# Attention scores with stacked split halves: new query and key layouts, a copy between partition halves, and a two-product score matmul

A Trainium2 kernel in raw Bass, reviewed for correctness before it was run.

## The reference

~~~python
import numpy as np
import jax
import jax.numpy as jnp
def _softmax(x, axis=-1):
    return jax.nn.softmax(x, axis=axis)
def _gelu(x):
    return jax.nn.gelu(x, approximate=True)
def _silu(x):
    return jax.nn.silu(x)
def _sigmoid(x):
    return jax.nn.sigmoid(x)
def _layernorm(x, axis=-1, eps=1e-5):
    m = jnp.mean(x, axis=axis, keepdims=True)
    v = jnp.var(x, axis=axis, keepdims=True)
    return (x - m) / jnp.sqrt(v + eps)
def _scatter_add(tgt, idx, src, axis=0):
    return tgt.at[idx].add(src)
def _segment_sum(src, seg, n):
    return jax.ops.segment_sum(src, seg, n)
kernel_name = 'mk_adj_preln_d2_adj_512_b2dbd4'
def setup_inputs(seed: int = 0):
    np.random.seed(seed)
    _w = jnp.asarray
    def _rec_inputs():
        import jax
        import jax.numpy as jnp
        _gk = jax.random.key(seed)
        x = -0.0002928 + 1 * jax.random.normal(jax.random.fold_in(_gk, 1), (64, 256, 512), jnp.float32)
        _w = (1.0 + jnp.arange(256, dtype=jnp.float32)) ** -0.5
        _w = _w / _w.mean()
        _pij = jnp.clip(0.03125 * _w[:, None] * _w[None, :], 0.0, 1.0)
        _a = jax.random.uniform(jax.random.fold_in(_gk, 2), (256, 256)) < _pij
        _af = _a.astype(jnp.float32)
        adj = _af
        return x, adj
    x, adj = _rec_inputs()
    def _L0_gnn_setup():
        import jax, jax.numpy as jnp
        import numpy as np
        B, N, D, H = (4, 2048, 512, 8)
        HD = D // H
        key = jax.random.key(seed)
        ks = jax.random.split(key, 10)
        x = jax.random.normal(ks[0], (B, N, D), dtype=jnp.float32)
        adj = (jax.random.uniform(ks[1], (N, N)) < 0.1).astype(jnp.float32)
        s = 1.0 / np.sqrt(D)
        Wq = jax.random.normal(ks[2], (D, D), dtype=jnp.float32) * s
        Wk = jax.random.normal(ks[3], (D, D), dtype=jnp.float32) * s
        Wv = jax.random.normal(ks[4], (D, D), dtype=jnp.float32) * s
        Wo = jax.random.normal(ks[5], (D, D), dtype=jnp.float32) * s
        bq = jnp.zeros((D,), jnp.float32)
        bk = jnp.zeros((D,), jnp.float32)
        bv = jnp.zeros((D,), jnp.float32)
        bo = jnp.zeros((D,), jnp.float32)
        return {'x': x, 'adj': adj, 'Wq': Wq, 'bq': bq, 'Wk': Wk, 'bk': bk, 'Wv': Wv, 'bv': bv, 'Wo': Wo, 'bo': bo}
    _L0_gnn_all = _L0_gnn_setup()
    _L0_gnn_in = {k: v for k, v in _L0_gnn_all.items() if k in ('Wq', 'bq', 'Wk', 'bk', 'Wv', 'bv', 'Wo', 'bo', )}
    del _L0_gnn_all
    def _L1_gnn_setup():
        import jax, jax.numpy as jnp
        import numpy as np
        B, N, D, O = (8, 4096, 512, 512)
        key = jax.random.key(seed)
        k1, k2, k3, k4 = jax.random.split(key, 4)
        x = jax.random.normal(k1, (B, N, D), dtype=jnp.float32)
        adj = jax.random.uniform(k2, (N, N), dtype=jnp.float32)
        weight = jax.random.normal(k3, (D, O), dtype=jnp.float32) * 0.02
        bias = jax.random.normal(k4, (O,), dtype=jnp.float32) * 0.02
        return {'x': x, 'adj': adj, 'weight': weight, 'bias': bias}
    _L1_gnn_all = _L1_gnn_setup()
    _L1_gnn_in = {k: v for k, v in _L1_gnn_all.items() if k in ('weight', 'bias', )}
    del _L1_gnn_all
    return {
        "x": x,
        "adj": adj,
        "L0_gnn_Wq": _L0_gnn_in["Wq"],
        "L0_gnn_bq": _L0_gnn_in["bq"],
        "L0_gnn_Wk": _L0_gnn_in["Wk"],
        "L0_gnn_bk": _L0_gnn_in["bk"],
        "L0_gnn_Wv": _L0_gnn_in["Wv"],
        "L0_gnn_bv": _L0_gnn_in["bv"],
        "L0_gnn_Wo": _L0_gnn_in["Wo"],
        "L0_gnn_bo": _L0_gnn_in["bo"],
        "L1_gnn_weight": _L1_gnn_in["weight"],
        "L1_gnn_bias": _L1_gnn_in["bias"],
    }
def reference(x, adj, L0_gnn_Wq, L0_gnn_bq, L0_gnn_Wk, L0_gnn_bk, L0_gnn_Wv, L0_gnn_bv, L0_gnn_Wo, L0_gnn_bo, L1_gnn_weight, L1_gnn_bias):
    import jax
    import jax.numpy as jnp
    def _L0_gnn_ref(x, adj, Wq, bq, Wk, bk, Wv, bv, Wo, bo):
        import jax, jax.numpy as jnp
        import numpy as np
        B, N, D, H = (4, 2048, 512, 8)
        HD = D // H
        b, n, d = x.shape
        q = (x @ Wq + bq).reshape(b, n, H, HD)
        k = (x @ Wk + bk).reshape(b, n, H, HD)
        v = (x @ Wv + bv).reshape(b, n, H, HD)
        scores = jnp.einsum('bqhd,bkhd->bhqk', q, k) / jnp.sqrt(jnp.float32(HD))
        scores = scores + (1.0 - adj)[None, None, :, :] * -1000000000.0
        attn = jax.nn.softmax(scores, axis=-1)
        out = jnp.einsum('bhqk,bkhd->bqhd', attn, v).reshape(b, n, d)
        return out @ Wo + bo
    def _L1_gnn_ref(x, adj, weight, bias):
        import jax, jax.numpy as jnp
        import numpy as np
        B, N, D, O = (8, 4096, 512, 512)
        y = jnp.einsum('nm,bmd->bnd', adj, x)
        out = jnp.einsum('bnd,do->bno', y, weight) + bias
        return out
    h = jnp.maximum(_layernorm(x, axis=-1), 0.0)
    x = x + _L0_gnn_ref(h, adj, L0_gnn_Wq, L0_gnn_bq, L0_gnn_Wk, L0_gnn_bk, L0_gnn_Wv, L0_gnn_bv, L0_gnn_Wo, L0_gnn_bo)
    h = jnp.maximum(_layernorm(x, axis=-1), 0.0)
    x = x + _L1_gnn_ref(h, adj, L1_gnn_weight, L1_gnn_bias)
    return x
_drawn_inputs = setup_inputs
def setup_inputs(seed=0):
    import zlib
    import numpy as np
    out = dict(_drawn_inputs(seed))
    spreads = {'L0_gnn_bq': (0.0, 0.8),
     'L0_gnn_bk': (0.0, 0.8),
     'L0_gnn_bv': (0.0, 0.1),
     'L0_gnn_bo': (0.0, 0.1)}
    factors = {'L1_gnn_bias': 7.348}
    for name, (base, spread) in spreads.items():
        noise = np.random.default_rng([zlib.crc32(name.encode()), seed]).standard_normal(out[name].shape)
        drawn = base * np.exp(spread * noise) if base else spread * noise
        out[name] = jnp.asarray(drawn.astype(out[name].dtype))
    for name, factor in factors.items():
        out[name] = (out[name] * factor).astype(out[name].dtype)
    return out
~~~

## The kernel before

This version passed the check below.

~~~python
from contextlib import ExitStack
import concourse.bass as bass
from concourse import mybir
F32 = mybir.dt.float32
F32R = mybir.dt.float32r
ALU = mybir.AluOpType
ACT = mybir.ActivationFunctionType
P = 128
EPS = 1e-5
MASK = 1e9
HUGE = 3.0e38
def adjacency_layers(nc, x, adj, Wq, bq, Wk, bk, Wv, bv, Wo, bo, W1, b1, out):
    NB, N, D = x.shape
    H = 8
    HD = D // H
    NT = N // P
    DC = D // P
    PAIRS = H // 2
    RING = 4
    SCALE = 1.0 / HD ** 0.5
    assert HD * 2 == P and PAIRS == DC and N * 2 == D and SCALE == 0.125
    FIRST, END = 2, NB - 2
    assert (END - FIRST) % RING == 0
    FILLS = [
        (0, "qk", 0), (0, "v", 0), (0, "v", 1),
        (1, "qk", 0), (1, "wo", 0), (1, "wo", 1),
        (2, "qk", 0), (2, "w1", 0), (2, "ht", 0), (2, "ht", 1),
        (3, "w1", 1), (3, "qk", 0), (3, "y", 0), (3, "y", 1),
    ]
    LATE = [(2, "ht", 1)]
    LAG = {"v": 0, "wo": 1, "ht": -1, "w1": 2, "y": 1}
    BANKS = 3
    def exists(batch):
        return not isinstance(batch, int) or 0 <= batch < NB
    def pair_exists(g):
        return not isinstance(g, int) or 0 <= g < NB * PAIRS
    def fill_count(i, f):
        slot, kind, part = FILLS[f]
        if kind == "qk":
            g = i * PAIRS + (slot + 1)
            return g + 1 if pair_exists(g) else None
        n = i - LAG[kind]
        return n * 2 + (part + 1) if exists(n) else None
    def fills_of(i, slot, late=False):
        return [f for f, fill in enumerate(FILLS)
                if fill[0] == slot and (fill in LATE) == late and fill_count(i, f) is not None]
    def bank_user_before(i, f):
        bank, k, t = f % BANKS, f, i
        while True:
            k -= 1
            if k < 0:
                k, t = len(FILLS) - 1, t - 1
                if isinstance(t, int) and t < -1:
                    return None
            if k % BANKS == bank and fill_count(t, k) is not None:
                return FILLS[k][1], fill_count(t, k)
    def times(eng, step):
        for i in range(-1, FIRST):
            step(i, i % RING)
        with eng.Fori(0, (END - FIRST) // RING) as m:
            for j in range(RING):
                step(m * RING + (FIRST + j), (FIRST + j) % RING)
        for i in range(END, NB + 2):
            step(i, i % RING)
    with ExitStack() as ctx:
        def sb(name, shape, dt=F32):
            return ctx.enter_context(nc.sbuf_tensor(name, shape, dt))
        def sem(name):
            return ctx.enter_context(nc.semaphore(name))
        def split_pair(name, shape):
            return sb(name + "_hi", shape, F32R), sb(name + "_lo", shape, F32R)
        wq, wk, wv, wo, w1 = (split_pair(n, [P, DC, D]) for n in ("wq", "wk", "wv", "wo", "w1"))
        adjT = split_pair("adjT", [P, NT, N])
        mask = sb("mask", [P, NT, N])
        cbias = sb("cbias", [P, D])
        obias = sb("obias", [P, D])
        ident = sb("ident", [P, P])
        stage = sb("stage", [P, 2, DC, D])
        bias_rows = sb("bias_rows", [3 * DC, P])
        bias_cols = sb("bias_cols", [P, 3 * DC])
        bqs = sb("bqs", [P, DC])
        ones = sb("ones", [1, P])
        nhalf, eps = sb("nhalf", [P, NT]), sb("eps", [P, NT])
        xr = sb("xr", [P, RING, NT, D])
        h = sb("h", [P, NT, D])
        hT = split_pair("hT", [P, DC, N])
        qT = split_pair("qT", [P, 2, N])
        kT = split_pair("kT", [P, 2, N])
        v = sb("v", [P, 2, NT, H, 2, HD], F32R)
        logit = sb("logit", [P, 2, NT, N])
        adjn = logit[:, 0, :, :]
        low = sb("low", [P, 2 * NT])
        prob = sb("prob", [P, 2, NT, N])
        b1_row = prob[0:1, 0, :, :].rearrange("p a b -> p (a b)")
        total = sb("total", [P, 2 * NT])
        rtotal = sb("rtotal", [P, 2 * NT])
        pT = split_pair("pT", [P, 2, NT, N])
        oT = split_pair("oT", [P, DC, N])
        omain, orest = sb("omain", [P, N]), sb("orest", [P, N])
        z = sb("z", [P, NT, D])
        bvb = z[:, 0, :].rearrange("p (c n) -> p c n", c=DC)
        bo_row = z[0:1, 1, :]
        h2 = split_pair("h2", [P, NT, D])
        yT = split_pair("yT", [P, DC, N])
        st1 = sb("st1", [P, NT, 6]); mv1 = sb("mv1", [P, NT, 2]); rs1 = sb("rs1", [P, NT]); ve1 = sb("ve1", [P, NT])
        st2 = sb("st2", [P, NT, 6]); mv2 = sb("mv2", [P, NT, 2]); rs2 = sb("rs2", [P, NT]); ve2 = sb("ve2", [P, NT])
        def bank(name):
            return ctx.enter_context(nc.psum_tensor(name, [P, 512], F32))
        dense = [bank(f"dense{b}") for b in range(BANKS)]
        score = [bank(f"score{e}") for e in range(2)]
        probT = [bank(f"probT{e}") for e in range(2)]
        attn = bank("attn")
        x_loaded = [sem(f"x_loaded{r}") for r in range(RING)]
        x_stored = [sem(f"x_stored{r}") for r in range(RING)]
        w_loaded = [sem(f"w_loaded{n}") for n in range(5)]
        adj_loaded, bias_loaded = sem("adj_loaded"), sem("bias_loaded")
        ident_ready, ones_ready, powers_ready = sem("ident_ready"), sem("ones_ready"), sem("powers_ready")
        w_hi, w_lo = sem("w_hi"), sem("w_lo")
        adj_turned, adj_hi, adj_lo = sem("adj_turned"), sem("adj_hi"), sem("adj_lo")
        mask_ready, bias_ready = sem("mask_ready"), sem("bias_ready")
        bias_turned, bias_cols_ready = sem("bias_turned"), sem("bias_cols_ready")
        bias_filled, cbias_ready = sem("bias_filled"), sem("cbias_ready")
        KINDS = ("qk", "v", "wo", "ht", "w1", "y")
        filled = {k: sem(f"{k}_filled") for k in KINDS}
        hi_done = {k: sem(f"{k}_hi_done") for k in ("qk", "v", "ht", "y")}
        drained = {k: sem(f"{k}_drained") for k in KINDS}
        score_filled, logit_ready, exp_done = sem("score_filled"), sem("logit_ready"), sem("exp_done")
        rtotal_ready, prob_ready = sem("rtotal_ready"), sem("prob_ready")
        probT_filled, pT_hi_done, pT_ready = sem("probT_filled"), sem("pT_hi_done"), sem("pT_ready")
        attn_filled, orest_ready, omain_ready = sem("attn_filled"), sem("orest_ready"), sem("omain_ready")
        oT_hi_done, oT_ready = sem("oT_hi_done"), sem("oT_ready")
        stats1, mv1_ready, rs1_ready, h_ready, xc_ready = (sem(n) for n in ("stats1", "mv1_ready", "rs1_ready", "h_ready", "xc_ready"))
        stats2, mv2_ready, rs2_ready, z_ready, xb_ready = (sem(n) for n in ("stats2", "mv2_ready", "rs2_ready", "z_ready", "xb_ready"))
        var1_ready, var2_ready = sem("var1_ready"), sem("var2_ready")
        h2_hi_done, h2_ready = sem("h2_hi_done"), sem("h2_ready")
        staged = [stage[:, 0, :, :], stage[:, 1, :, :],
                  xr[:, 2:4, :, :].rearrange("p a b d -> p (a b) d"), stage[:, 0, :, :], stage[:, 1, :, :]]
        def f32(ap):
            return ap.bitcast(F32)
        WEIGHTS = [(wq, Wq, -SCALE), (wk, Wk, 1.0), (wv, Wv, 1.0), (wo, Wo, 1.0), (w1, W1, 1.0)]
        block = ctx.enter_context(nc.Block())
        @block.sync
        def _(sp):
            def load_x(b, r):
                sp.dma_start(xr[:, r, :, :], x[b].rearrange("(t p) d -> p t d", p=P)).then_inc(x_loaded[r], 16)
            def load_w(n):
                sp.dma_start(staged[n], WEIGHTS[n][1].rearrange("(c p) n -> p c n", p=P)).then_inc(w_loaded[n], 16)
            load_x(0, 0)
            load_w(0)
            load_w(1)
            sp.dma_start(adjn[:, :, :], adj.rearrange("(t p) m -> p t m", p=P)).then_inc(adj_loaded, 16)
            load_w(2)
            load_x(1, 1)
            for n in (3, 4):
                sp.wait_ge(w_lo, n - 2)
                load_w(n)
            sp.wait_ge(w_lo, 3)
            load_x(2, 2)
            load_x(3, 3)
            def step(i, r):
                if exists(i - 2):
                    sp.wait_ge(drained["w1"], (i - 2) * NT + NT)
                    s = (r - 2) % RING
                    sp.dma_start(out[i - 2].rearrange("(t p) d -> p t d", p=P), xr[:, s, :, :]).then_inc(x_stored[s], 16)
                    if exists(i + 2):
                        sp.wait_ge(x_stored[s], (i - 2) * 4 + (16 - 4 * s))
                        load_x(i + 2, s)
            times(sp, step)
            for s in range(RING):
                sp.wait_ge(x_stored[s], 16 * (NB // RING))
        @block.gpsimd
        def _(pool):
            for n, b in enumerate((bq, bk, bv)):
                pool.dma_start(bias_rows[n * DC:(n + 1) * DC, :], b.rearrange("(c p) -> c p", p=P)).then_inc(bias_loaded, 16)
            pool.dma_start(bo_row, bo.rearrange("(a n) -> a n", a=1)).then_inc(bias_loaded, 16)
            pool.dma_start(b1_row, b1.rearrange("(a n) -> a n", a=1)).then_inc(bias_loaded, 16)
            pool.memset(nhalf[:, :], -0.5).then_inc(powers_ready, 1)
            pool.memset(eps[:, :], EPS).then_inc(powers_ready, 1)
            pool.memset(ident[:, :], 0.0).then_inc(ident_ready, 1)
            pool.memset(ones[:, :], 1.0).then_inc(ones_ready, 1)
            pool.wait_ge(ident_ready, 1)
            pool.affine_select(out=ident[:, :], in_=ident[:, :], compare_op=ALU.not_equal, fill=1.0,
                               base=0, pattern=[[-1, P]], channel_multiplier=1).then_inc(ident_ready, 1)
            pool.wait_ge(powers_ready, 2)
            def norm_scale(mv, mv_ready, ve, var_ready, rs, rs_ready, n):
                pool.wait_ge(mv_ready, (n + 1) * NT)
                pool.tensor_tensor(ve[:, :], mv[:, :, 1], eps[:, :], ALU.add).then_inc(var_ready, 1)
                pool.wait_ge(var_ready, n + 1)
                pool.tensor_tensor(rs[:, :], ve[:, :], nhalf[:, :], ALU.pow).then_inc(rs_ready, 1)
            def step(i, r):
                for c in range(PAIRS):
                    g = i * PAIRS + c
                    if pair_exists(g - 2):
                        pool.wait_ge(oT_hi_done, g - 1)
                        co = (c - 2) % PAIRS
                        pool.tensor_tensor(oT[1][:, co, :], omain[:, :], f32(oT[0][:, co, :]), ALU.subtract).then_inc(oT_ready, 1)
                    if c == 2 and exists(i - 1):
                        norm_scale(mv2, mv2_ready, ve2, var2_ready, rs2, rs2_ready, i - 1)
                    if pair_exists(g):
                        for e in range(2):
                            if e == 0:
                                pool.wait_ge(rtotal_ready, g + 1)
                            pool.tensor_tensor(
                                prob[:, e, :, :], prob[:, e, :, :],
                                rtotal[:, e * NT:(e + 1) * NT].unsqueeze(2).to_broadcast((P, NT, N)),
                                ALU.mult).then_inc(prob_ready, 1)
                    if c == 0 and exists(i + 1):
                        norm_scale(mv1, mv1_ready, ve1, var1_ready, rs1, rs1_ready, i + 1)
                    if c == 0 and exists(i - 1):
                        pool.wait_ge(h_ready, i * NT)
                        if isinstance(i, int) and i == 1:
                            pool.wait_ge(cbias_ready, 2)
                        s = (r - 1) % RING
                        for t in range(NT):
                            pool.tensor_tensor(xr[:, s, t, :], xr[:, s, t, :], cbias[:, :], ALU.add).then_inc(xc_ready, 1)
                    if c == 2 and exists(i - 1):
                        pool.wait_ge(z_ready, i * NT)
                        s = (r - 1) % RING
                        for t in range(NT):
                            pool.tensor_tensor(xr[:, s, t, :], xr[:, s, t, :], obias[:, :], ALU.add).then_inc(xb_ready, 1)
            times(pool, step)
        @block.scalar
        def _(act):
            def weight_hi(n):
                w, _, scale = WEIGHTS[n]
                act.wait_ge(w_loaded[n], 16)
                act.activation(w[0][:, :, :], staged[n], ACT.Copy, scale=scale).then_inc(w_hi, 1)
            def setup(i, c):
                if (i, c) == (-1, 3):
                    weight_hi(0)
                    weight_hi(1)
                    act.wait_ge(bias_ready, 1)
                if (i, c) == (0, 0):
                    act.wait_ge(adj_turned, 1)
                    act.activation(adjT[0][:, :, :].rearrange("p a b -> p (a b)"), score[0][:, :], ACT.Copy).then_inc(adj_hi, 1)
                    weight_hi(2)
                if (i, c) == (1, 0):
                    weight_hi(3)
                if (i, c) == (1, 1):
                    weight_hi(4)
            def hi_of_fill(i, r, f):
                slot, kind, part = FILLS[f]
                if kind not in hi_done:
                    return
                acc = dense[f % BANKS]
                count = fill_count(i, f)
                act.wait_ge(filled[kind], count)
                if kind == "qk":
                    c, ring = (slot + 1) % PAIRS, (slot + 1) % 2
                    act.activation(qT[0][:, ring, :], acc[:, 0:N], ACT.Identity, bias=bqs[:, c:c + 1])
                    act.activation(kT[0][:, ring, :], acc[:, N:2 * N], ACT.Identity,
                                   bias=bias_cols[:, DC + c:DC + c + 1]).then_inc(hi_done[kind], 1)
                elif kind == "v":
                    act.activation(v[:, r % 2, part, :, 0, :], acc[:, :].rearrange("p (h d) -> p h d", h=H), ACT.Copy).then_inc(hi_done[kind], 1)
                elif kind == "ht":
                    act.activation(hT[0][:, 2 * part:2 * part + 2, :].rearrange("p a b -> p (a b)"), acc[:, :],
                                   ACT.Relu).then_inc(hi_done[kind], 1)
                elif kind == "y":
                    act.activation(yT[0][:, 2 * part:2 * part + 2, :].rearrange("p a b -> p (a b)"), acc[:, :],
                                   ACT.Copy).then_inc(hi_done[kind], 1)
            def step(i, r):
                for c in range(PAIRS):
                    g = i * PAIRS + c
                    if isinstance(i, int):
                        setup(i, c)
                    if pair_exists(g - 1):
                        for e in range(2):
                            act.wait_ge(probT_filled, (g - 1) * 2 + (e + 1))
                            act.activation(pT[0][:, e, :, :].rearrange("p a b -> p (a b)"), probT[e][:, :],
                                           ACT.Copy).then_inc(pT_hi_done, 1)
                    if pair_exists(g - 2):
                        act.wait_ge(omain_ready, (g - 1) * 2)
                        act.activation(oT[0][:, (c - 2) % PAIRS, :], omain[:, :], ACT.Copy).then_inc(oT_hi_done, 1)
                    if pair_exists(g):
                        for e in range(2):
                            for t in range(NT):
                                k = e * NT + t
                                act.wait_ge(logit_ready, g * 2 * NT + (k + 1))
                                act.activation(prob[:, e, t, :], logit[:, e, t, :], ACT.Exp, bias=low[:, k:k + 1],
                                               scale=-1.0, accum_out=total[:, k:k + 1]).then_inc(exp_done, 1)
                    for f in fills_of(i, c):
                        hi_of_fill(i, r, f)
                    if c == 2 and exists(i - 1):
                        act.wait_ge(z_ready, i * NT)
                        for t in range(NT):
                            act.activation(h2[0][:, t, :], z[:, t, :], ACT.Relu).then_inc(h2_hi_done, 1)
                    if pair_exists(g - 1):
                        act.wait_ge(attn_filled, g)
                        for e in range(2):
                            act.activation(orest[e * HD:(e + 1) * HD, :], attn[HD:P, e * N:(e + 1) * N],
                                           ACT.Copy).then_inc(orest_ready, 1)
                    for f in fills_of(i, c, late=True):
                        hi_of_fill(i, r, f)
            times(act, step)
        @block.vector
        def _(dve):
            def lo(out_lo, acc, hi, inc, op0=ALU.add, scalar=0.0):
                return dve.scalar_tensor_tensor(out=out_lo, in0=acc, scalar=scalar, in1=hi, op0=op0,
                                                op1=ALU.subtract).then_inc(inc, 1)
            def weight_lo(n):
                w, _, scale = WEIGHTS[n]
                dve.wait_ge(w_hi, n + 1)
                dve.scalar_tensor_tensor(out=w[1][:, :, :], in0=staged[n], scalar=scale, in1=f32(w[0][:, :, :]),
                                         op0=ALU.mult, op1=ALU.subtract).then_inc(w_lo, 1)
            def setup(i, c):
                if (i, c) == (-1, 2):
                    dve.wait_ge(bias_turned, 1)
                    dve.tensor_copy(bias_cols[:, :], score[1][:, 0:3 * DC]).then_inc(bias_cols_ready, 1)
                    dve.wait_ge(bias_cols_ready, 1)
                    dve.tensor_scalar(bqs[:, :], bias_cols[:, 0:DC], -SCALE, None, ALU.mult).then_inc(bias_ready, 1)
                    dve.tensor_copy(bvb[:, :, :], bias_cols[:, 2 * DC:3 * DC].unsqueeze(2)
                                    .to_broadcast((P, DC, P))).then_inc(bias_ready, 1)
                    dve.wait_ge(bias_filled, 1)
                    dve.tensor_copy(obias[:, :], dense[1][:, :]).then_inc(cbias_ready, 1)
                if (i, c) == (-1, 3):
                    weight_lo(0)
                    weight_lo(1)
                if (i, c) == (0, 0):
                    dve.wait_ge(adj_loaded, 16)
                    dve.tensor_scalar(mask[:, :, :], adjn[:, :, :], -1.0, 1.0, ALU.mult, ALU.add).then_inc(mask_ready, 1)
                    dve.wait_ge(mask_ready, 1)
                    dve.tensor_scalar(mask[:, :, :], mask[:, :, :], MASK, None, ALU.mult).then_inc(mask_ready, 1)
                    dve.wait_ge(adj_hi, 1)
                    lo(adjT[1][:, :, :].rearrange("p a b -> p (a b)"), score[0][:, :],
                       f32(adjT[0][:, :, :]).rearrange("p a b -> p (a b)"), adj_lo)
                    weight_lo(2)
                if (i, c) == (1, 0):
                    dve.wait_ge(bias_filled, 2)
                    dve.tensor_copy(cbias[:, :], attn[:, :]).then_inc(cbias_ready, 1)
                    weight_lo(3)
                if (i, c) == (1, 1):
                    weight_lo(4)
            def statistics(src, st, stats, n):
                for t in range(NT):
                    dve.bn_stats(st[:, t, :], src[:, t, :]).then_inc(stats, 1)
                dve.wait_ge(stats, (n + 1) * NT)
            def mean_variance(st, mv, mv_ready):
                for t in range(NT):
                    dve.bn_aggr(mv[:, t, :], st[:, t, :]).then_inc(mv_ready, 1)
            def normalise(dst, src, mv, rs, done):
                for t in range(NT):
                    dve.tensor_scalar(dst[:, t, :], src[:, t, :], mv[:, t, 0:1], rs[:, t:t + 1],
                                      ALU.subtract, ALU.mult).then_inc(done, 1)
            def drain_fill(i, r, f):
                slot, kind, part = FILLS[f]
                acc = dense[f % BANKS]
                count = fill_count(i, f)
                if kind in hi_done:
                    dve.wait_ge(hi_done[kind], count)
                else:
                    dve.wait_ge(filled[kind], count)
                if kind == "qk":
                    c, ring = (slot + 1) % PAIRS, (slot + 1) % 2
                    dve.scalar_tensor_tensor(out=qT[1][:, ring, :], in0=acc[:, 0:N], scalar=bqs[:, c:c + 1],
                                             in1=f32(qT[0][:, ring, :]), op0=ALU.add, op1=ALU.subtract)
                    dve.scalar_tensor_tensor(out=kT[1][:, ring, :], in0=acc[:, N:2 * N], scalar=bias_cols[:, DC + c:DC + c + 1],
                                             in1=f32(kT[0][:, ring, :]), op0=ALU.add, op1=ALU.subtract)\
                       .then_inc(drained[kind], 1)
                elif kind == "v":
                    lo(v[:, r % 2, part, :, 1, :], acc[:, :].rearrange("p (h d) -> p h d", h=H),
                       f32(v[:, r % 2, part, :, 0, :]), drained[kind])
                elif kind == "ht":
                    lo(hT[1][:, 2 * part:2 * part + 2, :].rearrange("p a b -> p (a b)"), acc[:, :],
                       f32(hT[0][:, 2 * part:2 * part + 2, :]).rearrange("p a b -> p (a b)"), drained[kind], op0=ALU.max)
                elif kind == "y":
                    lo(yT[1][:, 2 * part:2 * part + 2, :].rearrange("p a b -> p (a b)"), acc[:, :],
                       f32(yT[0][:, 2 * part:2 * part + 2, :]).rearrange("p a b -> p (a b)"), drained[kind])
                elif kind == "wo":
                    s = (r - 1) % RING
                    dve.wait_ge(xc_ready, count)
                    dve.tensor_tensor(xr[:, s, part, :], acc[:, :], xr[:, s, part, :], ALU.add).then_inc(drained[kind], 1)
                elif kind == "w1":
                    s = (r - 2) % RING
                    dve.wait_ge(xb_ready, count)
                    dve.tensor_tensor(xr[:, s, part, :], acc[:, :], xr[:, s, part, :], ALU.add).then_inc(drained[kind], 1)
            def step(i, r):
                for c in range(PAIRS):
                    g = i * PAIRS + c
                    if isinstance(i, int):
                        setup(i, c)
                    if pair_exists(g):
                        dve.wait_ge(mask_ready, 2)
                    if pair_exists(g - 1):
                        for e in range(2):
                            if e == 1 and pair_exists(g):
                                dve.wait_ge(score_filled, g + 1)
                            dve.wait_ge(pT_hi_done, (g - 1) * 2 + (e + 1))
                            lo(pT[1][:, e, :, :].rearrange("p a b -> p (a b)"), probT[e][:, :],
                               f32(pT[0][:, e, :, :]).rearrange("p a b -> p (a b)"), pT_ready)
                    if c == 2 and exists(i - 1):
                        mean_variance(st2, mv2, mv2_ready)
                    if pair_exists(g):
                        if not pair_exists(g - 1):
                            dve.wait_ge(score_filled, g + 1)
                        for e in range(2):
                            for t in range(NT):
                                k = e * NT + t
                                dve.tensor_tensor_reduce(
                                    out=logit[:, e, t, :], in0=score[e][:, t * N:(t + 1) * N], in1=mask[:, t, :],
                                    scale=1.0, scalar=HUGE, op0=ALU.add, op1=ALU.min,
                                    accum_out=low[:, k:k + 1]).then_inc(logit_ready, 1)
                    fills = fills_of(i, c)
                    if pair_exists(g):
                        dve.wait_ge(exp_done, (g + 1) * 2 * NT)
                        dve.reciprocal(rtotal[:, :], total[:, :]).then_inc(rtotal_ready, 1)
                    first = next((k + 1 for k, f in enumerate(fills) if FILLS[f][1] == "qk"), 0)
                    for f in fills[:first]:
                        drain_fill(i, r, f)
                    if c == 0 and exists(i + 1):
                        n, s = i + 1, (r + 1) % RING
                        dve.wait_ge(x_loaded[s], n * 4 + (16 - 4 * s))
                        statistics(xr[:, s, :, :], st1, stats1, n)
                    if c == 1 and exists(i + 1):
                        s = (r + 1) % RING
                        dve.wait_ge(rs1_ready, i + 2)
                        normalise(h, xr[:, s, :, :], mv1, rs1, h_ready)
                    if c == 2 and exists(i - 1):
                        s = (r - 1) % RING
                        dve.wait_ge(rs2_ready, i)
                        normalise(z, xr[:, s, :, :], mv2, rs2, z_ready)
                    for f in fills[first:]:
                        drain_fill(i, r, f)
                    if c == 0 and exists(i + 1):
                        mean_variance(st1, mv1, mv1_ready)
                    if c == 2 and exists(i - 1):
                        for t in range(NT):
                            dve.wait_ge(h2_hi_done, (i - 1) * NT + (t + 1))
                            lo(h2[1][:, t, :], z[:, t, :], f32(h2[0][:, t, :]), h2_ready, op0=ALU.max)
                    if pair_exists(g - 1):
                        dve.wait_ge(orest_ready, g * 2)
                        if pair_exists(g - 2):
                            dve.wait_ge(oT_ready, g - 1)
                        for e in range(2):
                            own = slice(e * HD, (e + 1) * HD)
                            dve.tensor_tensor(omain[own, :], attn[0:HD, e * N:(e + 1) * N], orest[own, :],
                                              ALU.add).then_inc(omain_ready, 1)
                    for f in fills_of(i, c, late=True):
                        drain_fill(i, r, f)
                    if c == 1 and exists(i - 1):
                        s = (r - 1) % RING
                        dve.wait_ge(drained["wo"], i * NT)
                        statistics(xr[:, s, :, :], st2, stats2, i - 1)
            times(dve, step)
        @block.tensor
        def _(pe):
            def three(acc, a, b, first, last):
                pe.matmul(acc, a[0], b[0], start=first, stop=False)
                pe.matmul(acc, a[0], b[1], start=False, stop=False)
                return pe.matmul(acc, a[1], b[0], start=False, stop=last)
            def half(pair, *index):
                return pair[0][index], pair[1][index]
            ALL = slice(None)
            def cols(k, width=P):
                return slice(k * width, (k + 1) * width)
            def setup(i, c):
                if (i, c) == (-1, 2):
                    pe.wait_ge(ident_ready, 2)
                    pe.wait_ge(bias_loaded, 5 * 16)
                    pe.transpose(score[1][:, 0:3 * DC], bias_rows[:, :], ident[0:3 * DC, 0:3 * DC]).then_inc(bias_turned, 1)
                    pe.wait_ge(ones_ready, 1)
                    pe.matmul(dense[1][:, :], ones[:, :], b1_row, start=True, stop=True).then_inc(bias_filled, 1)
                if (i, c) == (-1, 3):
                    pe.wait_ge(adj_loaded, 16)
                    for t in range(NT):
                        for m in range(NT):
                            mm = pe.transpose(score[0][:, m * N + t * P:m * N + (t + 1) * P], adjn[:, t, cols(m)], ident[:, :])
                    mm.then_inc(adj_turned, 1)
                    pe.wait_ge(cbias_ready, 1)
                if (i, c) == (1, 0):
                    pe.wait_ge(bias_ready, 2)
                    pe.wait_ge(w_loaded[3], 16)
                    pe.wait_ge(omain_ready, 2 * (PAIRS - 1))
                    pe.matmul(attn[:, :], ones[:, :], bo_row, start=True, stop=False)
                    for k in range(DC):
                        mm = pe.matmul(attn[:, :], bvb[:, k, :], staged[3][:, k, :], start=False, stop=(k == DC - 1))
                    mm.then_inc(bias_filled, 1)
            def fill(i, r, f):
                slot, kind, part = FILLS[f]
                acc = dense[f % BANKS]
                before = bank_user_before(i, f)
                if before:
                    pe.wait_ge(drained[before[0]], before[1])
                static = isinstance(i, int)
                if kind == "qk":
                    if static and i == -1:
                        pe.wait_ge(w_lo, 2)
                    if slot == 3:
                        pe.wait_ge(drained["ht"], (i + 2) * 2)
                    c = (slot + 1) % PAIRS
                    for w, at in ((wq, 0), (wk, N)):
                        for k in range(DC):
                            mm = three(acc[:, at:at + N], half(w, ALL, k, cols(c)), half(hT, ALL, k, ALL),
                                       k == 0, k == DC - 1)
                elif kind == "v":
                    if static and i == 0:
                        pe.wait_ge(w_lo, 3)
                    for k in range(DC):
                        mm = three(acc[:, :], half(hT, ALL, k, cols(part)), half(wv, ALL, k, ALL), k == 0, k == DC - 1)
                elif kind == "ht":
                    if part == 0:
                        pe.wait_ge(h_ready, (i + 2) * NT)
                    for k in range(2):
                        for t in range(NT):
                            mm = pe.transpose(acc[:, k * N + t * P:k * N + (t + 1) * P],
                                              h[:, t, cols(2 * part + k)], ident[:, :])
                elif kind == "wo":
                    if part == 0:
                        pe.wait_ge(oT_ready, i * PAIRS)
                    if static and i == 1:
                        pe.wait_ge(w_lo, 4)
                    for k in range(DC):
                        mm = three(acc[:, :], half(oT, ALL, k, cols(part)), half(wo, ALL, k, ALL), k == 0, k == DC - 1)
                elif kind == "y":
                    if part == 0:
                        pe.wait_ge(h2_ready, i * NT)
                    if static and i == 1:
                        pe.wait_ge(adj_lo, 1)
                    for k in range(2):
                        for t in range(NT):
                            mm = three(acc[:, k * N:(k + 1) * N], half(h2, ALL, t, cols(2 * part + k)),
                                       half(adjT, ALL, t, ALL), t == 0, t == NT - 1)
                elif kind == "w1":
                    if part == 0:
                        pe.wait_ge(drained["y"], (i - 1) * 2)
                    if static and i == 2:
                        pe.wait_ge(w_lo, 5)
                    for k in range(DC):
                        mm = three(acc[:, :], half(yT, ALL, k, cols(part)), half(w1, ALL, k, ALL), k == 0, k == DC - 1)
                mm.then_inc(filled[kind], 1)
            def step(i, r):
                for c in range(PAIRS):
                    g = i * PAIRS + c
                    if isinstance(i, int):
                        setup(i, c)
                    if pair_exists(g - 1):
                        for e in range(2):
                            if pair_exists(g - 2):
                                pe.wait_ge(pT_ready, (g - 2) * 2 + (e + 1))
                            pe.wait_ge(prob_ready, (g - 1) * 2 + (e + 1))
                            for t in range(NT):
                                for m in range(NT):
                                    mm = pe.transpose(probT[e][:, m * N + t * P:m * N + (t + 1) * P],
                                                      prob[:, e, t, cols(m)], ident[:, :])
                            mm.then_inc(probT_filled, 1)
                    if pair_exists(g):
                        pe.wait_ge(drained["qk"], g + 1)
                        if pair_exists(g - 1):
                            pe.wait_ge(logit_ready, g * 2 * NT)
                        else:
                            pe.wait_ge(adj_lo, 1)
                        for t in range(NT):
                            for n, (qa, ka) in enumerate(((0, 0), (0, 1), (1, 0))):
                                for e in range(2):
                                    rowsl = slice(e * HD, (e + 1) * HD)
                                    mm = pe.matmul(score[e][:, t * N:(t + 1) * N], qT[qa][rowsl, c % 2, cols(t)],
                                                   kT[ka][rowsl, c % 2, :], start=(n == 0), stop=(n == 2))
                        mm.then_inc(score_filled, 1)
                    for f in fills_of(i, c):
                        fill(i, r, f)
                    if pair_exists(g - 1):
                        if pair_exists(g - 2):
                            pe.wait_ge(omain_ready, (g - 1) * 2)
                        if isinstance(i, int) and (i, c) == (1, 0):
                            pe.wait_ge(cbias_ready, 2)
                        co = (c - 1) % PAIRS
                        ring = (r if c else r - 1) % 2
                        if c == 1:
                            pe.wait_ge(drained["v"], i * NT + NT)
                        for e in range(2):
                            pe.wait_ge(pT_ready, (g - 1) * 2 + (e + 1))
                            for t in range(NT):
                                for n in range(2):
                                    mm = pe.matmul(attn[:, e * N:(e + 1) * N],
                                                   v[:, ring, t, 2 * co + e, :, :].rearrange("p a d -> p (a d)"),
                                                   pT[n][:, e, t, :], start=(t == 0 and n == 0),
                                                   stop=(t == NT - 1 and n == 1))
                        mm.then_inc(attn_filled, 1)
                    for f in fills_of(i, c, late=True):
                        fill(i, r, f)
            times(pe, step)
_INS = ["x", "adj", "L0_gnn_Wq", "L0_gnn_bq", "L0_gnn_Wk", "L0_gnn_bk", "L0_gnn_Wv", "L0_gnn_bv",
        "L0_gnn_Wo", "L0_gnn_bo", "L1_gnn_weight", "L1_gnn_bias"]
def kernel(**inputs):
    import numpy as _np
    import concourse.bacc as _bacc
    from concourse import mybir as _mybir
    from concourse.bass_utils import run_bass_kernel_spmd as _run
    nc = _bacc.Bacc("TRN2", target_bir_lowering=False, num_devices=1)
    arrays, args = {}, []
    for name in _INS:
        a = _np.ascontiguousarray(inputs[name])
        arrays[f"in_{name}_dram"] = a
        args.append(nc.dram_tensor(f"in_{name}_dram", a.shape, _mybir.dt.from_np(a.dtype), kind="ExternalInput").ap())
    shape = tuple(inputs["x"].shape)
    args.append(nc.dram_tensor("out_0_dram", shape, _mybir.dt.float32, kind="ExternalOutput").ap())
    adjacency_layers(nc, *args)
    r = _run(nc, [arrays], core_ids=[0])
    return r.results[0]["out_0_dram"]
~~~

## The change

The score product used three matmuls per head and row tile, each contracting over only 64 partitions. This version stacks a head's high and low query parts on the two partition halves and holds each key part on both halves. Two matmuls over all 128 partitions then give every cross term of the split, including low times low. The sync engine's DMA queue copies each key half across, signalled by `k_ready` and `k_doubled`.

~~~diff
--- before.py
+++ after.py
@@ -83,10 +83,10 @@
         nhalf, eps = sb("nhalf", [P, NT]), sb("eps", [P, NT])
         xr = sb("xr", [P, RING, NT, D])
         h = sb("h", [P, NT, D])
         hT = split_pair("hT", [P, DC, N])
-        qT = split_pair("qT", [P, 2, N])
-        kT = split_pair("kT", [P, 2, N])
+        qT = sb("qT", [P, 2, 2, N], F32R)
+        kT = sb("kT", [P, 2, 2, 2, N], F32R)
         v = sb("v", [P, 2, NT, H, 2, HD], F32R)
         logit = sb("logit", [P, 2, NT, N])
         adjn = logit[:, 0, :, :]
         low = sb("low", [P, 2 * NT])
@@ -123,8 +123,9 @@
         KINDS = ("qk", "v", "wo", "ht", "w1", "y")
         filled = {k: sem(f"{k}_filled") for k in KINDS}
         hi_done = {k: sem(f"{k}_hi_done") for k in ("qk", "v", "ht", "y")}
         drained = {k: sem(f"{k}_drained") for k in KINDS}
+        k_ready, k_doubled = sem("k_ready"), sem("k_doubled")
         score_filled, logit_ready, exp_done = sem("score_filled"), sem("logit_ready"), sem("exp_done")
         rtotal_ready, prob_ready = sem("rtotal_ready"), sem("prob_ready")
         probT_filled, pT_hi_done, pT_ready = sem("probT_filled"), sem("pT_hi_done"), sem("pT_ready")
         attn_filled, orest_ready, omain_ready = sem("attn_filled"), sem("orest_ready"), sem("omain_ready")
@@ -157,8 +158,16 @@
             sp.wait_ge(w_lo, 3)
             load_x(2, 2)
             load_x(3, 3)
             def step(i, r):
+                for c in range(PAIRS):
+                    g = i * PAIRS + (c + 1)
+                    if pair_exists(g):
+                        ring = (c + 1) % 2
+                        for e in range(2):
+                            own, other = slice(e * HD, (e + 1) * HD), slice((1 - e) * HD, (2 - e) * HD)
+                            sp.wait_ge(k_ready, g * 2 + (e + 1))
+                            sp.dma_start(kT[other, ring, e, :, :], kT[own, ring, e, :, :]).then_inc(k_doubled, 16)
                 if exists(i - 2):
                     sp.wait_ge(drained["w1"], (i - 2) * NT + NT)
                     s = (r - 2) % RING
                     sp.dma_start(out[i - 2].rearrange("(t p) d -> p t d", p=P), xr[:, s, :, :]).then_inc(x_stored[s], 16)
@@ -246,11 +255,14 @@
                 count = fill_count(i, f)
                 act.wait_ge(filled[kind], count)
                 if kind == "qk":
                     c, ring = (slot + 1) % PAIRS, (slot + 1) % 2
-                    act.activation(qT[0][:, ring, :], acc[:, 0:N], ACT.Identity, bias=bqs[:, c:c + 1])
-                    act.activation(kT[0][:, ring, :], acc[:, N:2 * N], ACT.Identity,
-                                   bias=bias_cols[:, DC + c:DC + c + 1]).then_inc(hi_done[kind], 1)
+                    for e in range(2):
+                        own = slice(e * HD, (e + 1) * HD)
+                        act.activation(qT[own, ring, e, :], acc[own, 0:N], ACT.Identity, bias=bqs[own, c:c + 1])
+                        a = act.activation(kT[own, ring, e, 0, :], acc[own, N:2 * N], ACT.Identity,
+                                           bias=bias_cols[own, DC + c:DC + c + 1])
+                    a.then_inc(hi_done[kind], 1)
                 elif kind == "v":
                     act.activation(v[:, r % 2, part, :, 0, :], acc[:, :].rearrange("p (h d) -> p h d", h=H), ACT.Copy).then_inc(hi_done[kind], 1)
                 elif kind == "ht":
                     act.activation(hT[0][:, 2 * part:2 * part + 2, :].rearrange("p a b -> p (a b)"), acc[:, :],
@@ -350,13 +362,20 @@
                 else:
                     dve.wait_ge(filled[kind], count)
                 if kind == "qk":
                     c, ring = (slot + 1) % PAIRS, (slot + 1) % 2
-                    dve.scalar_tensor_tensor(out=qT[1][:, ring, :], in0=acc[:, 0:N], scalar=bqs[:, c:c + 1],
-                                             in1=f32(qT[0][:, ring, :]), op0=ALU.add, op1=ALU.subtract)
-                    dve.scalar_tensor_tensor(out=kT[1][:, ring, :], in0=acc[:, N:2 * N], scalar=bias_cols[:, DC + c:DC + c + 1],
-                                             in1=f32(kT[0][:, ring, :]), op0=ALU.add, op1=ALU.subtract)\
-                       .then_inc(drained[kind], 1)
+                    for e in range(2):
+                        own, other = slice(e * HD, (e + 1) * HD), slice((1 - e) * HD, (2 - e) * HD)
+                        dve.scalar_tensor_tensor(out=kT[own, ring, e, 1, :], in0=acc[own, N:2 * N],
+                                                 scalar=bias_cols[own, DC + c:DC + c + 1],
+                                                 in1=f32(kT[own, ring, e, 0, :]), op0=ALU.add,
+                                                 op1=ALU.subtract).then_inc(k_ready, 1)
+                    for e in range(2):
+                        own, other = slice(e * HD, (e + 1) * HD), slice((1 - e) * HD, (2 - e) * HD)
+                        a = dve.scalar_tensor_tensor(out=qT[other, ring, e, :], in0=acc[own, 0:N],
+                                                     scalar=bqs[own, c:c + 1], in1=f32(qT[own, ring, e, :]),
+                                                     op0=ALU.add, op1=ALU.subtract)
+                    a.then_inc(drained[kind], 1)
                 elif kind == "v":
                     lo(v[:, r % 2, part, :, 1, :], acc[:, :].rearrange("p (h d) -> p h d", h=H),
                        f32(v[:, r % 2, part, :, 0, :]), drained[kind])
                 elif kind == "ht":
@@ -543,18 +562,18 @@
                                                       prob[:, e, t, cols(m)], ident[:, :])
                             mm.then_inc(probT_filled, 1)
                     if pair_exists(g):
                         pe.wait_ge(drained["qk"], g + 1)
+                        pe.wait_ge(k_doubled, (g + 1) * 32)
                         if pair_exists(g - 1):
                             pe.wait_ge(logit_ready, g * 2 * NT)
                         else:
                             pe.wait_ge(adj_lo, 1)
-                        for t in range(NT):
-                            for n, (qa, ka) in enumerate(((0, 0), (0, 1), (1, 0))):
-                                for e in range(2):
-                                    rowsl = slice(e * HD, (e + 1) * HD)
-                                    mm = pe.matmul(score[e][:, t * N:(t + 1) * N], qT[qa][rowsl, c % 2, cols(t)],
-                                                   kT[ka][rowsl, c % 2, :], start=(n == 0), stop=(n == 2))
+                        for e in range(2):
+                            for t in range(NT):
+                                for n in range(2):
+                                    mm = pe.matmul(score[e][:, t * N:(t + 1) * N], qT[:, c % 2, e, cols(t)],
+                                                   kT[:, c % 2, e, n, :], start=(n == 0), stop=(n == 1))
                         mm.then_inc(score_filled, 1)
                     for f in fills_of(i, c):
                         fill(i, r, f)
                     if pair_exists(g - 1):
~~~

## The check

The check is the build for the chip, then a run in the instruction-level simulator with its race detector on. The run must end, and the outputs must be finite and agree with the reference within bounds. The ways it can end:

A. it passes
B. a data race: two accesses to the same memory (SBUF, PSUM or DRAM) that nothing orders, a PSUM bank conflict among them
C. a semaphore race: a wait that different increments can meet, or an increment or clear that is not ordered with a wait and can change what the wait sees
D. deadlock or hang: instructions wait on each other for ever, whether the build finds the cycle, the simulator stops, or the run times out
E. NaN or inf turns up in an output or on the way
F. wrong values: finite, but they differ from the reference by more than the check allows
G. a read of memory that was never written or still holds another tile's data, or an access out of bounds
H. the build refuses the kernel: no space, an operand or instruction that the hardware rules do not allow, or a check of the builder such as low-precision accumulation
I. the chip stops the program with an error

## The review, before the run

**Operand and DMA rules.** `kT = sb("kT", [P, 2, 2, 2, N], F32R)` is copied by `sp.dma_start(kT[other, ring, e, :, :], kT[own, ring, e, :, :])`.

- Both sides carry the float32r dtype, and the queue is SP's.
- The Trainium skill's page "DMA: Bandwidth & Descriptors" says that a float32r source is read as float32, so a float32r destination always counts as a cast. It adds that casting DMAs are only for GpSimd's software path and that this split is enforced at build time.
- Every older DMA ends in an F32 tensor or in `out`: `staged`, `xr`, `adjn` and the bias rows. The passing version therefore gives no cover for this copy.
- Neither side goes through `f32(...)`, the bitcast used elsewhere in the kernel.

**SBUF space.** Bytes per partition:

- ten weight tensors: 81920
- `adjT`, `mask`, `cbias`, `obias`: 10240
- `ident`, `bias_rows`, `ones`: 1536
- `stage` and `xr`: 32768
- `h`, `hT`: 12288
- `qT` 4096 and `kT` 8192
- `v`: 16384
- `logit`, `prob`: 8192
- `pT`, `oT`: 16384
- `omain`, `orest`: 2048
- `z`, `h2`, `yT`: 20480
- small tensors: 288

The sum is 214816 bytes, about 209.8 KiB. The old layout had 4096 fewer, because `kT` doubles from 4 to 8 KiB, and came to 210720 bytes. The skill's page "SBUF — State Buffer" gives about 208 KiB (212992 bytes) usable after the descriptor scratch. The old kernel fits under that line and the new one is 1824 bytes over. All tensors sit in one `ExitStack`, so none is freed early.

**Ordering of `kT`.** This is safe.
- ACT writes the high part and increments `hi_done`. DVE waits on that, writes the low part and increments `k_ready`, and SP waits for `g * 2 + (e + 1)`.
- Reuse two pairs later is closed too. PE waits for `k_doubled` at `(g + 1) * 32` and runs score `g` before it issues the fill whose `filled["qk"]` lets ACT overwrite that ring slot.
- Own and copied halves of each `e` are disjoint.

**Ordering of `qT`.** ACT writes `own`, DVE writes `other`, and `drained["qk"]` follows DVE's last write. This is safe.

**Counts.** `k_ready` rises by 2 and `k_doubled` by 32 per pair. SP's `g = i * PAIRS + (c + 1)` matches the fill's `slot + 1`: pair 0 comes at `i = -1, c = 3`, and pair 256 is skipped. The copies of pair `g+1` cannot help meet pair `g`'s wait, because their fill is issued after that wait. This is safe.

**Deadlock.** Before its first step SP waits for `w_lo` 3.
- That comes from DVE's `setup(0, 0)`, which needs `adj_hi` and `weight_hi(2)` but no score.
- In later steps SP takes the key copies before the `drained["w1"]` wait. Slot 3 drains `w1` and then `qk`, so neither blocks the other.
- The load of `x[i+1]` is issued at the end of SP's step `i-1`, before DVE needs it in step `i`. No cycle is found.

**PSUM.** Each `score[e]` bank now runs its two column groups one after the other, each `start` then `stop`. A later `start` clears only the bits of a finished group. The `logit_ready` wait still guards reuse.

**Shapes and partitions.** Stationary is [128, 128] and moving is [128, 256]. The DVE form writes `qT[other]` from inputs on `own`. Its SBUF inputs, `in1` and `scalar`, share a start partition. Outputs on other partitions than the input already occur in the `orest` copies.

**Numerics.** `n = 0` gives qhi·khi + qlo·khi, and `n = 1` gives qhi·klo + qlo·klo. That is the full product. Scale and sign are unchanged, since `bqs` and `wq` still hold `-SCALE`.

**Least trusted place.** The float32r copy on SP's queue, with the growth of `kT` behind it. Both would stop the build before any instruction is simulated.

Chances: A 5%, B 1%, C 1%, D 1%, E 0.5%, F 1%, G 0.5%, H 89%, I 1%.

Forecast: H.

## The result

The version was refused by the build.

~~~text
AssertionError: ran out of SBUF while allocating tensor yT_lo (dt.float32r[128, 4, 256]); need 4096B, have 2144B (base=227200, top=229344)
  line 615, in kernel: adjacency_layers(nc, *args)
  line 104, in adjacency_layers: yT = split_pair("yT", [P, DC, N])
  line 71, in split_pair: return sb(name + "_hi", shape, F32R), sb(name + "_lo", shape, F32R)
  line 67, in sb: return ctx.enter_context(nc.sbuf_tensor(name, shape, dt))
~~~

## The repair

A later version passed the same check. Against the failing version:

~~~diff
--- before.py
+++ after.py
@@ -79,7 +79,7 @@
         bias_rows = sb("bias_rows", [3 * DC, P])
         bias_cols = sb("bias_cols", [P, 3 * DC])
         bqs = sb("bqs", [P, DC])
-        ones = sb("ones", [1, P])
+        bvb = obias[:, :].rearrange("p (c n) -> p c n", c=DC)
         nhalf, eps = sb("nhalf", [P, NT]), sb("eps", [P, NT])
         xr = sb("xr", [P, RING, NT, D])
         h = sb("h", [P, NT, D])
@@ -91,15 +91,12 @@
         adjn = logit[:, 0, :, :]
         low = sb("low", [P, 2 * NT])
         prob = sb("prob", [P, 2, NT, N])
-        b1_row = prob[0:1, 0, :, :].rearrange("p a b -> p (a b)")
         total = sb("total", [P, 2 * NT])
         rtotal = sb("rtotal", [P, 2 * NT])
         pT = split_pair("pT", [P, 2, NT, N])
         oT = split_pair("oT", [P, DC, N])
         omain, orest = sb("omain", [P, N]), sb("orest", [P, N])
-        z = sb("z", [P, NT, D])
-        bvb = z[:, 0, :].rearrange("p (c n) -> p c n", c=DC)
-        bo_row = z[0:1, 1, :]
+        z = stage[:, 0, 0:NT, :]
         h2 = split_pair("h2", [P, NT, D])
         yT = split_pair("yT", [P, DC, N])
         st1 = sb("st1", [P, NT, 6]); mv1 = sb("mv1", [P, NT, 2]); rs1 = sb("rs1", [P, NT]); ve1 = sb("ve1", [P, NT])
@@ -114,7 +111,8 @@
         x_stored = [sem(f"x_stored{r}") for r in range(RING)]
         w_loaded = [sem(f"w_loaded{n}") for n in range(5)]
         adj_loaded, bias_loaded = sem("adj_loaded"), sem("bias_loaded")
-        ident_ready, ones_ready, powers_ready = sem("ident_ready"), sem("ones_ready"), sem("powers_ready")
+        ident_ready, powers_ready = sem("ident_ready"), sem("powers_ready")
+        bo_loaded, b1_loaded = sem("bo_loaded"), sem("b1_loaded")
         w_hi, w_lo = sem("w_hi"), sem("w_lo")
         adj_turned, adj_hi, adj_lo = sem("adj_turned"), sem("adj_hi"), sem("adj_lo")
         mask_ready, bias_ready = sem("mask_ready"), sem("bias_ready")
@@ -166,7 +164,7 @@
                         for e in range(2):
                             own, other = slice(e * HD, (e + 1) * HD), slice((1 - e) * HD, (2 - e) * HD)
                             sp.wait_ge(k_ready, g * 2 + (e + 1))
-                            sp.dma_start(kT[other, ring, e, :, :], kT[own, ring, e, :, :]).then_inc(k_doubled, 16)
+                            sp.dma_start(f32(kT[other, ring, e, :, :]), f32(kT[own, ring, e, :, :])).then_inc(k_doubled, 16)
                 if exists(i - 2):
                     sp.wait_ge(drained["w1"], (i - 2) * NT + NT)
                     s = (r - 2) % RING
@@ -181,12 +179,10 @@
         def _(pool):
             for n, b in enumerate((bq, bk, bv)):
                 pool.dma_start(bias_rows[n * DC:(n + 1) * DC, :], b.rearrange("(c p) -> c p", p=P)).then_inc(bias_loaded, 16)
-            pool.dma_start(bo_row, bo.rearrange("(a n) -> a n", a=1)).then_inc(bias_loaded, 16)
-            pool.dma_start(b1_row, b1.rearrange("(a n) -> a n", a=1)).then_inc(bias_loaded, 16)
+            pool.dma_start(cbias[:, :], bo.partition_broadcast(P)).then_inc(bo_loaded, 16)
             pool.memset(nhalf[:, :], -0.5).then_inc(powers_ready, 1)
             pool.memset(eps[:, :], EPS).then_inc(powers_ready, 1)
             pool.memset(ident[:, :], 0.0).then_inc(ident_ready, 1)
-            pool.memset(ones[:, :], 1.0).then_inc(ones_ready, 1)
             pool.wait_ge(ident_ready, 1)
             pool.affine_select(out=ident[:, :], in_=ident[:, :], compare_op=ALU.not_equal, fill=1.0,
                                base=0, pattern=[[-1, P]], channel_multiplier=1).then_inc(ident_ready, 1)
@@ -218,11 +214,14 @@
                     if c == 0 and exists(i - 1):
                         pool.wait_ge(h_ready, i * NT)
                         if isinstance(i, int) and i == 1:
-                            pool.wait_ge(cbias_ready, 2)
+                            pool.wait_ge(cbias_ready, 1)
+                            pool.dma_start(obias[:, :], b1.partition_broadcast(P)).then_inc(b1_loaded, 16)
                         s = (r - 1) % RING
                         for t in range(NT):
                             pool.tensor_tensor(xr[:, s, t, :], xr[:, s, t, :], cbias[:, :], ALU.add).then_inc(xc_ready, 1)
                     if c == 2 and exists(i - 1):
+                        if isinstance(i, int) and i == 1:
+                            pool.wait_ge(b1_loaded, 16)
                         pool.wait_ge(z_ready, i * NT)
                         s = (r - 1) % RING
                         for t in range(NT):
@@ -322,8 +321,6 @@
                     dve.tensor_scalar(bqs[:, :], bias_cols[:, 0:DC], -SCALE, None, ALU.mult).then_inc(bias_ready, 1)
                     dve.tensor_copy(bvb[:, :, :], bias_cols[:, 2 * DC:3 * DC].unsqueeze(2)
                                     .to_broadcast((P, DC, P))).then_inc(bias_ready, 1)
-                    dve.wait_ge(bias_filled, 1)
-                    dve.tensor_copy(obias[:, :], dense[1][:, :]).then_inc(cbias_ready, 1)
                 if (i, c) == (-1, 3):
                     weight_lo(0)
                     weight_lo(1)
@@ -337,8 +334,9 @@
                        f32(adjT[0][:, :, :]).rearrange("p a b -> p (a b)"), adj_lo)
                     weight_lo(2)
                 if (i, c) == (1, 0):
-                    dve.wait_ge(bias_filled, 2)
-                    dve.tensor_copy(cbias[:, :], attn[:, :]).then_inc(cbias_ready, 1)
+                    dve.wait_ge(bo_loaded, 16)
+                    dve.wait_ge(bias_filled, 1)
+                    dve.tensor_tensor(cbias[:, :], attn[:, :], cbias[:, :], ALU.add).then_inc(cbias_ready, 1)
                     weight_lo(3)
                 if (i, c) == (1, 1):
                     weight_lo(4)
@@ -474,24 +472,20 @@
             def setup(i, c):
                 if (i, c) == (-1, 2):
                     pe.wait_ge(ident_ready, 2)
-                    pe.wait_ge(bias_loaded, 5 * 16)
+                    pe.wait_ge(bias_loaded, 3 * 16)
                     pe.transpose(score[1][:, 0:3 * DC], bias_rows[:, :], ident[0:3 * DC, 0:3 * DC]).then_inc(bias_turned, 1)
-                    pe.wait_ge(ones_ready, 1)
-                    pe.matmul(dense[1][:, :], ones[:, :], b1_row, start=True, stop=True).then_inc(bias_filled, 1)
                 if (i, c) == (-1, 3):
                     pe.wait_ge(adj_loaded, 16)
                     for t in range(NT):
                         for m in range(NT):
                             mm = pe.transpose(score[0][:, m * N + t * P:m * N + (t + 1) * P], adjn[:, t, cols(m)], ident[:, :])
                     mm.then_inc(adj_turned, 1)
-                    pe.wait_ge(cbias_ready, 1)
                 if (i, c) == (1, 0):
                     pe.wait_ge(bias_ready, 2)
                     pe.wait_ge(w_loaded[3], 16)
                     pe.wait_ge(omain_ready, 2 * (PAIRS - 1))
-                    pe.matmul(attn[:, :], ones[:, :], bo_row, start=True, stop=False)
                     for k in range(DC):
-                        mm = pe.matmul(attn[:, :], bvb[:, k, :], staged[3][:, k, :], start=False, stop=(k == DC - 1))
+                        mm = pe.matmul(attn[:, :], bvb[:, k, :], staged[3][:, k, :], start=(k == 0), stop=(k == DC - 1))
                     mm.then_inc(bias_filled, 1)
             def fill(i, r, f):
                 slot, kind, part = FILLS[f]
@@ -580,7 +574,7 @@
                         if pair_exists(g - 2):
                             pe.wait_ge(omain_ready, (g - 1) * 2)
                         if isinstance(i, int) and (i, c) == (1, 0):
-                            pe.wait_ge(cbias_ready, 2)
+                            pe.wait_ge(cbias_ready, 1)
                         co = (c - 1) % PAIRS
                         ring = (r if c else r - 1) % 2
                         if c == 1:
~~~

## Which parts matter

Each of these was run through the same check:

- only the part of the repair at lines 487 to 583 (from `pe.wait_ge(cbias_ready, 1)`) of the failing version: was refused by the build, as before
- the repair without its part at lines 221 to 326 (from `pool.wait_ge(cbias_ready, 2)`) of the failing version: deadlocked ("DeadlockException: Deadlock detected! / simulate(): machine quiescent with 42 timeline(s) still parked — deadlock: /   core 0 I-2039: parked on SemWait { wait: SyncWait { sync_type: semaphore, id: 128, ant_name: Some("bias_filled"), wait_mode: sem_ge_imm, wait_value: Some(1), wait_reg: None }, receive_overhead_ns: 7 }")

## Why

The fault is one of space. `kT = sb("kT", [P, 2, 2, 2, N], F32R)` takes 2 × 2 × 2 × 256 × 4 = 8192 bytes per partition, where the two old `kT` tensors took 2048 each. `qT` stays at 4096 in all, so the change adds 4096 bytes and gives nothing back. Every tensor is entered into one `ExitStack`, so none is released before the end.

The message can be worked out from the code. The payload of all tensors allocated before `yT_lo` is 210560 bytes. The tool reports base=227200, which is 16640 more. Of that, 16384 agrees with the 16 KiB descriptor scratch, and 256 is left for rounding of small tensors or other reserved bytes; the message does not say which. With top=229344, 2144 bytes remain and `yT_lo` needs 4 × 256 × 4 = 4096. With the old `kT`, the same sum gives base 223104, and `yT_lo` would end at 227200. The statistics tensors after it carry only 160 bytes of payload, so the old version fitted.

In the repair, `z = stage[:, 0, 0:NT, :]` replaces an allocation of 4096 bytes, which is exactly what `kT` added. Dropping `ones = sb("ones", [1, P])` frees 512 more. By arithmetic `z` alone is enough and `ones` alone is not, since 2144 + 512 = 2656. Neither was run alone.

Much of the rest makes the new home of `z` legal. `bvb` and `bo_row` were views of `z`, and `stage[:, 0]` receives Wq and later Wo, so both had to move. `bvb` becomes a view of `obias`. bo is broadcast by DMA into `cbias`, and b1 into `obias` once `cbias_ready` shows that `bvb` has been read. Those broadcasts remove the row matmuls, and with them the need for `ones`. `z` is first written at step 1, c == 2. By then PE has read `staged[3]` (DVE waits on `bias_filled`), and ACT's and DVE's uses of it are done.

The runs of parts agree. The part from line 487 alone touches no allocation and was refused as before. The repair without lines 221 to 326 got past the build, so the lines outside that part lift the refusal.

That second run then deadlocked on a mismatch of its own. In code order, DVE's old `dve.wait_ge(bias_filled, 1)` stands in setup (-1, 2). PE's only remaining increment of `bias_filled` stands in setup (1, 0), behind `pe.wait_ge(omain_ready, 2 * (PAIRS - 1))`. DVE raises `omain_ready` only after the place where it is parked. So DVE waits for PE, and PE cannot get there without DVE.

The repair cures the fault: `kT` keeps its new size and the later version passed.

The `f32(...)` views on the SP copy have nothing to do with this message. Allocation stops at line 104, before any DMA is described. Whether the float32r copy would have been refused next is not run. The Trainium skill's page "DMA: Bandwidth & Descriptors" says that such a destination counts as a cast, which only GpSimd's DMAs may do.

## On a chip

The shortage is real on the chip as well, though no program was built that could run. The skill's page "SBUF — State Buffer" gives 224 KiB (229376 bytes) of active memory per partition, less 16 KiB for GpSimd DMA descriptors, which this kernel uses; the code's 214816 bytes of payload plus that 16384 make 231200.

## The review in hindsight

The forecast of H was right, and the review's SBUF sum holds the real cause, though the review ranked the float32r copy before it: old layout 210720 bytes, new layout 214816, limit 212992, with the growth put down to `kT` doubling. The step that made it sound was setting old against new and seeing that the passing version lay under the line and the new one over it. Its "1824 bytes over" leaves out 256 bytes of rounding or reserve and 32 at the top; by the tool's figures the whole payload is about 2112 over.

There is one real flaw, in the order. "The float32r copy on SP's queue, with the growth of `kT` behind it" puts the DMA first. The tensors are allocated at the top of `adjacency_layers`, before `nc.Block()` and any `sp.dma_start`, so a lack of space is met first. A running sum would also have named the tensor: 210560 bytes before `yT_lo` is under 212992, and 4096 more is over. The float32r suspicion itself is neither confirmed nor refuted by any run.

## What to carry to other kernels

When a change doubles or restacks an on-chip tensor, add up the bytes per partition of every live tensor before and after, and compare both with the active size less the descriptor scratch. A kernel that passed with only a couple of KiB to spare has no room for one more 4 KiB buffer. If a dead staging buffer is reused to win the space, follow every view that lived in the old buffer, and move both ends of each semaphore together: the run with half of the bias path moved deadlocked.
